# A change to a kernel

A Trainium2 kernel in raw Bass. Each change is traced through the code before it is run; then its result is given, and at the end why.

## The inputs

From the reference program:

~~~python
kernel_name = 'mk_conv_attn_hybrid_d2_conv_nchw128_r2_a4537f'
~~~

The reference program's inputs, by name, type and shape:

~~~text
x: float32 [4, 64, 32, 32]
L0_conv_ln1_w: float32 [64]
L0_conv_ln1_b: float32 [64]
L0_conv_qkv_w: float32 [192, 64]
L0_conv_proj_w: float32 [64, 64]
L0_conv_proj_b: float32 [64]
L0_conv_ln2_w: float32 [64]
L0_conv_ln2_b: float32 [64]
L0_conv_fc1_w: float32 [128, 64]
L0_conv_fc1_b: float32 [128]
L0_conv_fc2_w: float32 [64, 128]
L0_conv_fc2_b: float32 [64]
L1_attn_Wq: float32 [512, 64]
L1_attn_Wk: float32 [512, 64]
L1_attn_Wv: float32 [512, 64]
L1_attn_Wu: float32 [64, 512]
L1_attn_bu: float32 [64]
L1_ffn_W: float32 [64, 64]
L1_ffn_V: float32 [64, 64]
L1_ffn_gamma: float32 [64]
L1_ffn_beta: float32 [64]
~~~

## The kernel

This version passes the check below. Parts that the changes do not touch are left out, as marked.

~~~python
from contextlib import ExitStack
import concourse.bass as bass
from concourse import mybir
F32 = mybir.dt.float32
BF16 = mybir.dt.bfloat16
I32 = mybir.dt.int32
ALU = mybir.AluOpType
ACT = mybir.ActivationFunctionType
AX_X = mybir.AxisListType.X
P = 128
B, C, N = 4, 64, 1024
HALF = N // 2
H0 = 4
HD = C // H0
HP = P // H0
KT = N // P
PARTS = 3
RUNS = (((0, 0), (1, 1)), ((0, 1), (0, 2)), ((1, 0), (2, 0)))
TERMS = sum(len(r) for r in RUNS)
KQ = TERMS * HD
QT = KT // 2
ROWS = H0 * QT
PIECES = ROWS * 2
UNITS = KT * 2
H1 = 8
W = 32
TQ = 4
TG = HALF // TQ
NG = P // (H1 * TQ)
GU = TG // NG
GK = W + TQ
BLOCKS = HALF // W
BK = 2 * W
BQ = H1 * W
PAD = W - 1
XW = HALF + W
WX_PARTS = B + 1
STAGES = 4
TOKS = 2
PAIRS = BLOCKS // 2
PPS = PAIRS // STAGES
PPT = PAIRS // TOKS
UPS = GU // STAGES
UPB = UPS // 2
RC = HALF // STAGES
GSEL = 2
UPG = GU // GSEL
UQ = NG * TQ
M1_ROWS = GSEL * PARTS * UPG
MASKED = -1e30
L = 8
CH = HALF // L
RUNNERS = 2
BR = B // RUNNERS
COLS = BR * CH
PASSES = 2
WARM = 1 + (PASSES - 1) * L
NORM_CUTS = (0, 1, 3, L - 1, L)
ALL_PASSES = 2 * CH
START_TOL = 2.0 ** -18
GRAM_LIMIT = 4.0
VECTORS = ["ln1_w", "ln1_b", "proj_b", "ln2_w", "ln2_b", "fc1_b", "fc2_b", "attn_b", "gamma", "beta"]
FIRST = {"mean_c": P, "center": P, "vectors": len(VECTORS)}
SECOND = {"wq": P, "wk": P, "wv": P}
HEADS = {"wk_heads": P, "wq_heads": P}
REST = {"ident": P, "mean_all": P, "shift_half": P, "den_select": P, "window_mask": UPB * 2 * GK + P,
        "block_ones": C, "unit_tokens": P, "part_scale": 4, "wproj": C, "wproj_c": P, "wfc1": 2 * P, "wfc2": C, "w_in": P, "v_rec": P}
EARLY = {"w1q": H1 * C, "w1k": H1 * C, "w1v": H1 * C, "w1u": H1 * C, "unit_select": UPG * P}
def layernorm_stages(b, which, i=0):
    return [(n, b, which, i) for n in ("ln_mean", "ln_square", "ln_var", "ln_scale")]
def project_stages(b):
    return [*layernorm_stages(b, 1), ("project", b), ("split", b), ("project_v", b)]
def max_stages(b, half, units, done=0):
    pieces = [("max_piece", b, half, i) for i in range(done, PIECES)]
    per = -(-len(pieces) // (units - 1))
    out = [pieces[i * per:(i + 1) * per] for i in range(units - 1)]
    return out + [[("max_neg", b, half), ("max_rows", b, half), ("max_parts", b, half)]]
def mlp_stages(b):
    return [("den", b), ("den_exp", b), ("o_norm", b, 0), ("o_norm", b, 1), ("proj", b), *layernorm_stages(b, 2), ("fc1", b), ("fc2", b)]
def merged(main, other, start=0):
    room = [ROOM.get(name, 1.0) for name, *_ in other]
    cost = [0.0 if i < start else COST.get(name, 1.0) for i, (name, *_) in enumerate(main)]
    out, done, total, through = [], 0, 0.0, 0.0
    for x, c in zip(main, cost):
        out.append(x)
        through += c
        while done < len(other) and total + room[done] <= sum(room) * through / sum(cost) + 1e-6:
            if not through:
                break
            total += room[done]
            out.append(other[done])
            done += 1
    return out + other[done:]
UNIFY_CUT = 3
MAX_UNITS = 7
VALUES_AFTER = 4
MAX_EARLY = 4
FIRST_GAP = 3
COST = {"scores": 1.71, "values": 1.77, "max_piece": 0.62}
def unify_parts(b):
    return 2 if b == B - 1 else 1
def out_stages(b, i):
    return [*layernorm_stages(b, 4, i), ("wx", b, i)]
def window_stages(b):
    out = [("keys", b), ("round", b)]
    for h in range(H1):
        out.append(("queries", b, h))
        if h:
            out.append(("round_query", b, h - 1))
    out += [("tokens", b, 0), ("round_query", b, H1 - 1)] + [("tokens", b, r) for r in range(1, TOKS)]
    for r in range(STAGES):
        out += [("windows", b, r), ("win_max", b, r)]
    out += [("win_rows", b), ("win_parts", b), ("blk_scores", b, 0)]
    for r in range(STAGES):
        if r + 1 < STAGES:
            out.append(("blk_scores", b, r + 1))
        out += [("blk_den", b, r), ("blk_pv", b, r), ("blk_out", b, r)]
    unify = [[("unify", b, h, i) for h in range(0, H1, 2)] for i in range(unify_parts(b))]
    if len(unify) > 1:
        at = out.index(("blk_out", b, UNIFY_CUT)) + 1
        first = unify[0] + out_stages(b, 0)
        out[at:] = merged(out[at:], first)
    return out + unify[-1]
def rest_stages(b):
    return [*mlp_stages(b), *layernorm_stages(b, 3), *window_stages(b), *out_stages(b, 0)]
def attend_stages(b):
    out = []
    for half in range(2):
        if half == 0:
            ahead = max_stages(b, 1, MAX_UNITS, 0 if b else MAX_EARLY)
        else:
            ahead = max_stages(b + 1, 0, MAX_UNITS) if b + 1 < B else []
        ahead += [[]] * (KT - len(ahead))
        for j in range(KT):
            u = half * KT + j
            pieces = ahead[j]
            for h in range(H0):
                out += [("scores", b, u, h), *pieces[len(pieces) * h // H0:len(pieces) * (h + 1) // H0]]
                if u and h + 1 == VALUES_AFTER:
                    out.append(("values", b, u - 1))
    return out + [("values", b, UNITS - 1)]
ROOM = {"ln_mean": 4.11, "ln_square": 1.1, "ln_var": 2.94, "ln_scale": 1.52, "den": 1.74, "den_exp": 0.55,
        "o_norm": 5.57, "proj": 2.66, "fc1": 4.2, "fc2": 3.08, "keys": 0.9, "round": 1.3, "round_query": 0.64,
        "queries": 1.0, "tokens": 0.22, "windows": 2.36, "win_max": 0.74, "win_rows": 0.69, "win_parts": 3.81,
        "blk_scores": 1.51, "blk_den": 1.0, "blk_pv": 2.57, "blk_out": 1.5, "unify": 0.49, "wx": 1.38}
LAST_CUT = 1
PRODUCTS_AT = 16
def order_of_stages():
    norm, (project, split, project_v) = project_stages(0)[:4], project_stages(0)[4:]
    pieces = [("max_piece", 0, 0, i) for i in range(PIECES)]
    out = [*norm, ("direct", 0), project, *pieces[:H0], split, project_v]
    for i in range(H0, PIECES, H0):
        out += pieces[i:i + H0]
        if i >= PRODUCTS_AT:
            out += [("products", k) for k in range((i - PRODUCTS_AT) // H0 * 2, (i - PRODUCTS_AT) // H0 * 2 + 2)]
    out += [*max_stages(0, 0, 2)[-1], *(("max_piece", 0, 1, i) for i in range(MAX_EARLY))]
    for b in range(B):
        main = attend_stages(b)
        first = project_stages(b + 1) if b < B - 1 else []
        other = rest_stages(b - 1) if b else []
        start = FIRST_GAP * len(first)
        if first:
            main[:start] = [y for i, x in enumerate(main[:start])
                            for y in ([x, first[i // FIRST_GAP]] if i % FIRST_GAP == FIRST_GAP - 1 else [x])]
            start += len(first)
        if b + 1 == B:
            cut = other.index(("blk_scores", b - 1, LAST_CUT))
            end = other.index(("ln_mean", b - 1, 4, 0))
            other, late, norm = other[:cut], other[cut:end], other[end:end + 4]
        out += [*([("masks",)] if b == 1 else []), *merged(main, other, start)]
    early = mlp_stages(B - 1)
    out += merged(late, early)
    for x, y in zip(norm, layernorm_stages(B - 1, 3)):
        out += [x, y]
    return out + [("wx", B - 2, 0), *window_stages(B - 1), *out_stages(B - 1, 1)]
def build(nc, a, out):
    with ExitStack() as ctx:
        def sb(name, shape, dt=F32):
            return ctx.enter_context(nc.sbuf_tensor(name, shape, dt))
        def sem(name):
            return ctx.enter_context(nc.semaphore(name))
        pack = {n: sb("s_" + n, [P, sum(cols.values())]) for n, cols in (("first", FIRST), ("second", SECOND), ("rest", REST))}
        zs = sb("zs", [P, TG * H1 * TQ])
        pack["early"] = zs[:, 0:sum(EARLY.values())]
        x3 = sb("x3", [P, B, HALF])
        pack["heads"] = x3[:, 0, 0:sum(HEADS.values())]
        t = {}
        for which, cols in (("first", FIRST), ("second", SECOND), ("heads", HEADS), ("rest", REST), ("early", EARLY)):
            at = 0
            for n, width in cols.items():
                t[n] = pack[which][:, at:at + width]
                at += width
        v = {n: t["vectors"][:, i:i + 1] for i, n in enumerate(VECTORS)}
        for n in ("w1q", "w1k", "w1v", "w1u"):
            t[n] = t[n].rearrange("p (h m) -> p h m", h=H1)
        t["wfc1"] = t["wfc1"].rearrange("p (a m) -> p a m", a=2)
        t["unit_select"] = t["unit_select"][0:M1_ROWS + UQ, :].rearrange("p (u m) -> p u m", u=UPG)
        v_cross = t["unit_tokens"]
        eps = sb("eps", [P, 1])
        unit_sel = sb("unit_sel", [M1_ROWS + UQ, UPG, P], BF16)
        win_mask = sb("win_mask", [P, UPB * 2 * GK + P], BF16)
        abd = sb("abd", [P, H1, P])
        gbd = sb("gbd", [P, H1, P])
        zeros16 = abd[:, :, :].rearrange("p h m -> p (h m)").bitcast(BF16)
        ones16 = unit_sel[:, :, :].rearrange("p u m -> p (u m)")
        X = sb("X", [P, B, HALF])
        ln_q = sb("ln_q", [P, HALF])
        ln_l = sb("ln_l", [P, HALF])
        ln_r = sb("ln_r", [P, HALF])
        x_ln = sb("x_ln", [P, HALF])
        qk_bias = sb("qk_bias", [P, 2, 2])
        v_bias = sb("v_bias", [P, 1])
        fc1_bias = sb("fc1_bias", [P, 1])
        proj_bias = sb("proj_bias", [P, 1])
        qk_part = sb("qk_part", [P, 2, PARTS, HALF], BF16)
        hi_rows, mid_rows, lo_rows = (qk_part[:, :, r, :] for r in range(PARTS))
        qk_rest = sb("qk_rest", [P, 2, HALF])
        QX_all = [sb(f"QX{i}", [P, 2, H0, HALF], BF16) for i in range(2)]
        KX_all = [sb(f"KX{i}", [P, 2, H0, HALF], BF16) for i in range(2)]
        QX = [x[0:KQ + PARTS, :, :, :] for x in QX_all]
        KX = [x[0:KQ + PARTS, :, :, :] for x in KX_all]
        VT = [sb(f"VT{i}", [P, KT, H0, HP]) for i in range(2)]
# ... lines 223 to 266 left out
        T = ctx.enter_context(nc.psum_tensor("T", [P, 3, 512], F32))
        O = ctx.enter_context(nc.psum_tensor("O", [P, 512], F32))
        R = ctx.enter_context(nc.psum_tensor("R", [P, 4, 512], F32))
        scratch = nc.dram_tensor("qk_scratch", [B, 2, 2, PARTS, HD, H0, HALF], BF16, kind="Internal").ap()
        names = """x0_in first_in second_in heads_in x_in rest_in early_in fills pool_fills unit_sel_done abd_mm gbd_mm abd_done
            ln_ctr ln_sq ln_var ln_log ln_rstd ln_norm
            bias_mm bias_done direct_mm k_direct q_direct fold_mm fold_done qk_mm v_mm qk_hi qk_rst qk_mid qk_lo qk_dram qk_in v_copied
            max_mm max_red negmax negmax_t mx_h mx_r mx_m mx_done shift_in
            st_mm exp_done pv_mm o_copied den_in den_mm den_log rden_done den_prod rden_new o_normed proj_mm x1_done
# ... lines 276 to 283 left out
        def half_rows(h):
            return slice(h * C, (h + 1) * C)
        def block_of(pair, odd):
            return pair // 2 * 4 + pair % 2 + 2 * odd
        def qk_rows(q, half):
            return half_rows(q ^ half)
        def bias_bank(half):
            return (R[:, 3, :], O[:, :])[half]
        timeline = order_of_stages()
        lns = [a for name, *a in timeline if name == "ln_mean"]
        def ln_no(b, which, i=0):
            return lns.index([b, which, i])
        def ln_cols(b, which, i):
            r0, r1 = unify_rounds(b, i) if which == 4 else (0, STAGES)
            return slice(r0 * RC, r1 * RC)
        def ln_in(b, which, i):
            return {1: X[:, b, :], 2: x1[:, :], 3: x2s[b % 2][:, :], 4: x3[:, b, :]}[which][:, ln_cols(b, which, i)]
        def apart(b, which=2):
            return b == B - 1 and which in (2, 3)
        def ln_bufs(b, which, i=0):
            return {n: x[:, ln_cols(b, which, i)] for n, x in (last_ln if apart(b, which) else own_ln).items()}
        def ln_bank(b, which, i, k):
            if apart(b, which):
                bank = T[:, k, :]
            elif which == 4 and i + 1 < unify_parts(b):
                bank = R[:, 3 - k, :]
            elif which == 4 and b == B - 1:
                bank = T[:, k, :]
            else:
                bank = R[:, k, :]
            return bank[:, ln_cols(b, which, i)]
        def chunks(b, i):
            c = ln_cols(b, 4, i)
            return slice(c.start // L, c.stop // L)
        def wx_bank(b, i):
            return R[:, 2 if i + 1 < unify_parts(b) else 1, :][:, ln_cols(b, 4, i)]
        def ln_dst(b, which, i=0):
            if which < 3:
                return x_ln[:, :]
            if which == 3:
                return xn
            return ln_bufs(b, which, i)["ln_d"] if (b, which) == (B - 2, 4) else xh[:, ln_cols(b, which, i)]
        def pair(b):
            return T[:, 0:2, :] if apart(b) else R[:, 0:2, :]
        def single(b):
            return T[:, 2, :] if apart(b) else R[:, 0, :]
        QK_READS = sum(len(r) // len({term[q] for term in r}) for r in RUNS for q in range(2))
        def head_rows(h):
            return slice(h * HP, h * HP + HD)
        def direct_bank(q, half):
            return T[:, 1, :] if q == 0 else (T[:, 0, :], O[:, :])[half]
        def max_place(b, half, i):
            if (b, half) == (0, 0):
                rest, h = divmod(i, H0)
                nt, kh = divmod(rest, 2)
            else:
                h, rest = divmod(i, QT * 2)
                nt, kh = divmod(rest, 2)
            return h, nt, kh
        def v_bank(b):
            return R[:, 2 if b < 2 else 0, :]
        def recip_bufs(b):
            return (last_rlog, last_rden, last_rstep) if apart(b) else (rlog[:, :, :], rden[:, :, :], rstep[:, :, :])
        def dens(b):
            return pair(b) if apart(b) else den_sb[:, :, :]
        def unify_rounds(b, i):
            return (0, STAGES) if unify_parts(b) == 1 else ((0, UNIFY_CUT), (UNIFY_CUT, STAGES))[i]
        def ring_count(name, b, *rest):
            if name == "scores":
                return "exp_done", (b * UNITS + rest[0]) * H0 + rest[1] + 1
            if name == "max_piece":
                return "max_red", (2 * b + rest[0]) * PIECES + rest[1] + 1
            return "mx_r", 2 * b + rest[0] + 1
        banks = [T[:, 0, :], T[:, 1, :], T[:, 2, :], R[:, 3, :], R[:, 0, :], R[:, 1, :], R[:, 2, :]]
        OWN, LENT = (0, 1, 2), (3, 6)
        ring, ring_free, lent_free, norm_free = {}, {}, {}, []
        def plan_ring():
            shared, owner, turn = (*OWN, 3), {}, {}
            for at, (name, b, *rest) in enumerate((*a, None)[:max(2, len(a))] for a in timeline):
# ... lines 363 to 367 left out
                elif item == ("ln_mean", 2, 1, 0):
                    shared = (*OWN, *LENT)
                    norm_free.extend((owner[4], owner[5]))
                elif name == "blk_scores" and rest == [0]:
                    shared, lent_free[b] = OWN, [owner[i] for i in LENT]
                elif name == "blk_den" and rest == [STAGES - 1]:
                    shared = (*OWN, *LENT)
                    for i in LENT:
# ... lines 376 to 381 left out
        def unify_bank(b, i, odd):
            return R[:, (2 if i + 1 < unify_parts(b) else 0) + odd, :]
        def s1_bank(b, r):
            return T[:, 0:2, :] if b == B - 1 and r % 2 else R[:, 2:4, :]
        def den1_bank(b, r):
            return R[:, 0:2, :]
        def pv1_bank(b, r):
            return [T[:, 2, :], O[:, :]] if b == B - 1 else [R[:, 0, :], R[:, 1, :]]
        def win_bank(b, r):
            return R[:, 2:4, :] if b == B - 1 and r % 2 == 0 else R[:, 0:2, :]
        def z_banks(b):
            return 4 if b == B - 1 else 2
        def z_cast_of(h):
            return (z16[:, :, h, :].rearrange("p (i t) q -> p i t q", i=BLOCKS),
                    z[:, :, h, :].rearrange("p i (t q) -> p i t q", q=TQ))
        def z_copies(b, h):
            bank = R[:, h % z_banks(b), :].rearrange("p (i q) -> p i q", q=W)
            if h % 2 == 0:
                return [(z[:, :, h, :], bank)]
            return [(z[half_rows(half), :, h, :], bank[half_rows(1 - half), :, :]) for half in range(2)]
        def rden1(b, r):
            return last_rden if b == B - 1 and r % 2 else rden[:, :, :]
        def rnn_bank(step, i):
            bank = (T[:, 0, :], T[:, 1, :], T[:, 2, :], R[:, 3, :])[2 * i + step % 2]
            return bank[:, 0:COLS].rearrange("p (b c) -> p b c", b=BR)
        own_ln = {"ln_d": den_sb[:, 0, :], "ln_q": ln_q[:, :], "ln_l": ln_l[:, :], "ln_r": ln_r[:, :]}
        def run(stages):
            for name, *args in timeline:
                if name in stages:
                    stages[name](*args)
        block = ctx.enter_context(nc.Block())
        @block.sync
        def _(sp):
            def load_x(b0, b1, signal):
                for half in range(2):
                    sp.dma_start(X[half_rows(half), b0:b1, :],
                                 a["x"][b0:b1, :, half * HALF:(half + 1) * HALF].rearrange("b c n -> c b n")).then_inc(g[signal], 16)
# ... lines 419 to 424 left out
            def relayout(b):
# ... lines 426 to 434 left out
                for run_ in RUNS:
                    for q, dst in enumerate((QX[b % 2], KX[b % 2])):
                        parts = sorted({term[q] for term in run_})
                        p0, n = parts[0], len(parts)
                        for again in range(len(run_) // n):
                            at = row + again * HD
                            sp.dma_start(dst[at:at + n * HD, :, :, :].rearrange("p a h n -> p a (h n)"),
                                         scratch[b, :, q, p0:p0 + n].rearrange("a r d h n -> (r d) a (h n)")
                                         ).then_inc(g["qk_in"], 16)
                    row += len(run_) * HD
            def shift_rows(b, half):
                sp.wait_ge(g["mx_done"], 2 * b + half + 1)
                sp.dma_start(QX[b % 2][KQ:KQ + PARTS, half, :, :].rearrange("p h (t n) -> p (h t) n", n=P),
                             mx_part[:, :]).then_inc(g["shift_in"], 16)
            def spread_den(b, u):
                half, j = divmod(u, KT)
                if j < KT - 1 or apart(b):
                    return
                sp.wait_ge(g["o_copied"], 2 * b + half + 1)
                for h in range(H0):
                    sp.dma_start(den_sb[h * HP:h * HP + HD, half, :], o_sb[h * HP + HD:(h + 1) * HP, half, :]).then_inc(g["den_in"], 16)
            run({"split": relayout, "max_parts": shift_rows, "values": spread_den})
            def store():
                for half in range(2):
                    sp.dma_start(out[:, :, half * HALF:(half + 1) * HALF].rearrange("b c n -> c b n"),
                                 res[half_rows(half), :, :]).then_inc(g["out_done"], 16)
# ... lines 461 to 470 left out
        def _(pool):
# ... lines 472 to 480 left out
            pool.wait_ge(g["pool_fills"], 6)
            def round_query(b, h):
                n = b * H1 + h
                if b == B - 1:
                    if h % 2:
                        return
                    n = b * H1 + h // 2
                pool.wait_ge(g["z_copied"], b * H1 + h + 1)
                if n:
                    pool.wait_ge(g["z_cast"], n)
                if b and h == 0:
                    pool.wait_ge(g["fin_mm"], b)
                nc.gpsimd.tensor_copy(*z_cast_of(h)).then_inc(g["z_cast"], 1)
            def split(b):
                for half in range(2):
                    pool.wait_ge(g["qk_rst"], 2 * b + half + 1)
                    nc.gpsimd.tensor_copy(mid_rows[:, half, :], qk_rest[:, half, :]).then_inc(g["qk_mid"], 1)
                for half in range(2):
                    pool.wait_ge(g["qk_mid"], 2 * b + half + 1)
                    last = nc.gpsimd.tensor_tensor(lo_rows[:, half, :], qk_rest[:, half, :], mid_rows[:, half, :], ALU.subtract)
                last.then_inc(g["qk_lo"], 1)
            run({"round_query": round_query, "split": split})
            pool.wait_ge(g["unit_sel_done"], 1)
            nc.gpsimd.memset(v_cross, 0.0).then_inc(g["cross_zero"], 1)
            pool.wait_ge(g["cross_zero"], 1)
            nc.gpsimd.tensor_copy(v_cross[half_rows(0), half_rows(1)], t["v_rec"][half_rows(0), half_rows(0)]).then_inc(g["cross_done"], 1)
        @block.tensor
        def _(pe):
            mm = nc.tensor.matmul
            def keep_clock(n, src=zeros16, bank=T[:, 2, :]):
                for _ in range(n):
                    mm(bank, src[:, 0:P], src[:, 0:512], start=True, stop=True)
            def in_columns(bank, left, right):
                for j in range(0, P, 32):
                    last = mm(bank[j:j + 32, :], left[:, j:j + 32], right, start=True, stop=True)
                return last
            def ln_mean(b, which, i):
                if which == 1 and b >= 3:
                    pe.wait_ge(g["wx_copied"], b - 2)
                elif which == 1 and b:
                    pe.wait_ge(g["qk_rst"], 2 * b)
                    pe.wait_ge(g["x_in"], 32)
                    if b == 1:
                        pe.wait_ge(g["fold_done"], 3)
                    elif b == 2:
                        for free in norm_free:
                            pe.wait_ge(g[free[0]], free[1])
                elif which == 2:
                    pe.wait_ge(g["x1_done"], b + 1)
                elif which == 3:
                    pe.wait_ge(g["x2_done"], b + 1)
                elif which == 4:
                    pe.wait_ge(g["x3_done"], b + 1 + i)
                in_columns(ln_bank(b, which, i, 0), t["center"], ln_in(b, which, i)).then_inc(g["ln_ctr"], 1)
            def ln_var(b, which, i):
                if which == 1 and b < 1:
                    keep_clock(2)
                pe.wait_ge(g["ln_sq"], ln_no(b, which, i) + 1)
                in_columns(ln_bank(b, which, i, 1), t["mean_c"], ln_bufs(b, which, i)["ln_q"]).then_inc(g["ln_var"], 1)
            def direct(b):
                keep_clock(4)
                pe.wait_ge(g["heads_in"], 16)
                pe.wait_ge(g["second_in"], 16)
                for half in range(2):
                    for q, w in enumerate(("wq", "wk")):
                        mm(bias_bank(half)[qk_rows(q, half), 0:1], t[w][half_rows(half), half_rows(half)], v["ln1_b"][half_rows(half), :],
                           start=True, stop=True)
                for q, w in enumerate(("wq_heads", "wk_heads")):
                    last = mm(bias_bank(q)[:, 1:2], t[w][half_rows(0), :], v["ln1_b"][half_rows(0), :], start=True, stop=True)
                last.then_inc(g["bias_mm"], 1)
                keep_clock(4)
                pe.wait_ge(g["ln_norm"], ln_no(b, 1) + 1)
                for q, half in ((1, 0), (0, 0), (1, 1)):
                    if half:
                        pe.wait_ge(g["bias_done"], 2)
                    mm(direct_bank(q, half), t[("wq_heads", "wk_heads")[q]][half_rows(half), :], x_ln[half_rows(half), :],
                       start=True, stop=True).then_inc(g["direct_mm"], 1)
            def project(b):
                pe.wait_ge(g["ln_norm"], ln_no(b, 1) + 1)
                for half in range(2):
                    for q, w in enumerate(("wq", "wk")):
                        last = mm(R[qk_rows(q, half), half, :], t[w][half_rows(half), half_rows(half)], x_ln[half_rows(half), :],
                                  start=True, stop=True)
                    last.then_inc(g["qk_mm"], 1)
            def project_v(b):
                if b == 1:
                    pe.wait_ge(g["abd_done"], 4)
                elif b >= 2:
                    pe.wait_ge(g["qk_rst"], 2 * b + 1)
                for j in range(QT):
                    last = mm(v_bank(b)[:, j * P:(j + 1) * P], x_ln[:, j * P:(j + 1) * P], t["wv"], start=True, stop=True)
                last.then_inc(g["v_mm"], 1)
            def max_piece(b, half, i):
                h, nt, kh = max_place(b, half, i)
                if (b, half) == (0, 0):
                    if i == 0:
                        pe.wait_ge(g["k_direct"], 1)
                        pe.wait_ge(g["q_direct"], 1)
                    elif i == H0:
                        pe.wait_ge(g["k_direct"], 2)
                elif i == 0:
                    pe.wait_ge(g["qk_in"], 16 * QK_READS * (b + 1))
                free = ring_free["max_piece", b, half, i]
                if free:
                    pe.wait_ge(g[free[0]], free[1])
                tokens_, keys_ = slice(nt * P, (nt + 1) * P), slice(kh * HALF, (kh + 1) * HALF)
                if (b, half) == (0, 0):
                    sides = q_heads[head_rows(h), tokens_], k_heads[head_rows(h), keys_]
                else:
                    sides = QX[b % 2][0:KQ, half, h, tokens_], KX[b % 2][0:KQ, kh, h, :]
                in_columns(ring["max_piece", b, half, i], *sides).then_inc(g["max_mm"], 1)
            def max_rows(b, half):
                pe.wait_ge(g["negmax"], 2 * b + half + 1)
                free = ring_free["max_rows", b, half]
                if free:
                    pe.wait_ge(g[free[0]], free[1])
                mm(ring["max_rows", b, half][0:PARTS * ROWS, 0:P], neg_max[:], t["ident"],
                   start=True, stop=True).then_inc(g["negmax_t"], 1)
            def scores(b, u, h):
                half, j = divmod(u, KT)
                if j == 0 and h == 0:
                    pe.wait_ge(g["shift_in"], 16 * (2 * b + half + 1))
                free = ring_free["scores", b, u, h]
                if free:
                    pe.wait_ge(g[free[0]], free[1])
                in_columns(ring["scores", b, u, h], KX[b % 2][:, j // QT, h, j % QT * P:(j % QT + 1) * P], QX[b % 2][:, half, h, :]).then_inc(g["st_mm"], 1)
            def values(b, u):
                half, j = divmod(u, KT)
                n = b * UNITS + u
                if u == 0:
                    pe.wait_ge(g["v_copied"], b + 1)
                if n == 0:
                    pe.wait_ge(g["abd_done"], 4)
                elif j == 0:
                    pe.wait_ge(g["o_copied"], 2 * b + half)
                pe.wait_ge(g["exp_done"], H0 * (n + 1))
                for h in range(H0):
                    last = mm(O[h * HP:(h + 1) * HP, :], VT[b % 2][:, j, h, :], probs[:, u % 2, h, :],
                              start=(j == 0), stop=(j == KT - 1))
                last.then_inc(g["pv_mm"], 1)
            def den(b):
                if not apart(b):
                    return
                pe.wait_ge(g["o_copied"], 2 * (b + 1))
                for half in range(2):
                    last = mm(pair(b)[:, half, :], t["den_select"], o_sb[:, half, :], start=True, stop=True)
                last.then_inc(g["den_mm"], 1)
            def proj(b):
                if b + 2 < B:
                    pe.wait_ge(g["qk_rst"], 2 * (b + 3))
                    pe.wait_ge(g["v_copied"], b + 3)
                elif not apart(b):
                    pe.wait_ge(g["wx_copied"], b)
                for half in range(2):
                    pe.wait_ge(g["o_normed"], 2 * b + half + 1)
                    last = mm(single(b)[half_rows(half), :], t["wproj"], o_norm[:, half, :], start=True, stop=True)
                last.then_inc(g["proj_mm"], 1)
            def fc1(b):
                pe.wait_ge(g["ln_norm"], ln_no(b, 2) + 1)
                for half in range(2):
                    last = mm(pair(b)[:, half, :], t["wfc1"][half_rows(half), half, :], x_ln[half_rows(half), :], start=True, stop=True)
                last.then_inc(g["fc1_mm"], 1)
            def fc2(b):
                pe.wait_ge(g["gelu_done"], b + 1)
                for half in range(2):
                    last = mm(single(b)[half_rows(half), :], t["wfc2"], hid[:, half, :], start=True, stop=True)
                last.then_inc(g["fc2_mm"], 1)
            def keys(b):
                if b == B - 1:
                    keep_clock(3, ones16)
            def queries(b, h):
                if h == 0:
                    pe.wait_ge(g["ln_norm"], ln_no(b, 3) + 1)
                    if b == B - 1:
                        pe.wait_ge(g["wx_copied"], b)
                if h % 2:
                    return
                if h >= z_banks(b):
                    pe.wait_ge(g["z_copied"], b * H1 + h - z_banks(b) + 2)
                    if b == B - 1:
                        pe.wait_ge(g["z_moved"], (h - z_banks(b)) // 2 + 1)
                for odd in range(2):
                    for half in range(2):
                        last = mm(R[half_rows(half ^ odd), (h + odd) % z_banks(b), :], abd[half_rows(half), h + odd, half_rows(half)],
                                  xn[half_rows(half), :], start=True, stop=True)
                    last.then_inc(g["z_mm"], 1)
            def tokens(b, r):
                pe.wait_ge(g["z_copied"], b * H1 + H1 - z_banks(b) + 1 + r)
                if b == B - 1:
                    pe.wait_ge(g["z_moved"], 2 + r)
                if r == 0:
                    pe.wait_ge(g["xp_pad"], b + 1)
                for k in range(PPT):
                    first = block_of(r * PPT + k, 0) * W
                    last = nc.tensor.transpose(R[:, r, k * P:(k + 1) * P], xp[:, first:first + P], t["ident"])
                last.then_inc(g["tok_mm"], 1)
            def windows(b, r):
                if r == 0:
                    pe.wait_ge(g["xbd_cast"], b + 1)
                    pe.wait_ge(g["z_cast"], H1 * (b + 1) - (H1 // 2 if b == B - 1 else 0))
                    if b == B - 1:
                        pe.wait_ge(g["z_cast_odd"], H1 // 2)
                if b < B - 1:
                    pe.wait_ge(*((g["sw_max"], b * STAGES + r) if r else (g["tok_copied"], (b + 1) * TOKS)))
                elif r == 1:
                    pe.wait_ge(g["tok_copied"], (b + 1) * TOKS)
                elif r:
                    pe.wait_ge(g["sw_max"], b * STAGES + r - 1)
                for k in range(2):
                    bank = win_bank(b, r)[:, k, :]
                    for gi in range(NG):
                        rows = slice(gi * 32, (gi + 1) * 32)
                        mm(bank[rows, 0:UPB * 2 * GK], win_mask[:, UPB * 2 * GK:][:, rows], win_mask[:, 0:UPB * 2 * GK], start=True, stop=False)
                    for i in range(UPB):
                        for gi in range(NG):
                            tg = ((r * 2 + k) * UPB + i) * NG + gi
                            last = mm(bank[gi * 32:(gi + 1) * 32, i * 2 * GK:(i + 1) * 2 * GK], z16[:, tg, :, :],
                                      xbd16[:, :, tg * TQ:tg * TQ + GK], start=False, stop=(i == UPB - 1))
                last.then_inc(g["sw_mm"], 1)
            def win_rows(b):
                if b == B - 1:
                    keep_clock(3, ones16)
                pe.wait_ge(g["m1_rep"], b + 1)
                by_head = t["ident"].rearrange("p (g h q) -> p h g q", g=NG, h=H1)
                for gs in range(GSEL):
                    last = mm(R[0:M1_ROWS, 0, gs * P:(gs + 1) * P], neg_m1[:, gs, :, :], by_head, start=True, stop=True)
                last.then_inc(g["m1_t"], 1)
            def blk_scores(b, r):
                n = b * STAGES + r
                if r == 0:
                    if b == B - 1:
                        keep_clock(7, ones16)
                    pe.wait_ge(g["m1_done"], b + 1)
                    for free in lent_free[b]:
                        pe.wait_ge(g[free[0]], free[1])
                elif b + 1 < B:
                    pe.wait_ge(g["p1_exp"], n)
                elif r >= 2:
                    pe.wait_ge(g["p1_exp"], n - 1)
                s1 = s1_bank(b, r)
                for half in range(2):
                    for k in range(PPS):
                        i = r * PPS + k
                        by_head = s1[:, half, k * BQ:(k + 1) * BQ].rearrange("p (h q) -> p h q", h=H1)
                        for uu in range(2):
                            mm(by_head[:, :, uu * UQ:(uu + 1) * UQ], unit_sel[:, (i % 4) * 4 + uu * 2 + half, :], m1_part[:, i // 4, :],
                               start=(k == 0 and uu == 0), stop=False)
                for k in range(PPS):
                    for odd in range(2):
# ... lines 730 to 734 left out
            def blk_den(b, r):
                n = b * STAGES + r
                pe.wait_ge(g["p1_exp"], n + 1)
                if b == B - 1 and r:
                    pe.wait_ge(g["den1_log"], n)
                elif r:
                    pe.wait_ge(g["y1_done"], n)
                for half in range(2):
                    for odd in range(2):
                        last = mm(den1_bank(b, r)[half_rows(half), odd, :], t["block_ones"][half_rows(odd), :], p1[half_rows(odd), r % 2, half, :],
                                  start=True, stop=True)
                last.then_inc(g["den1_mm"], 1)
# ... lines 747 to 759 left out
            def unify(b, h0, i):
                r0, r1 = unify_rounds(b, i)
                if h0 == 0:
                    pe.wait_ge(g["y1_done"], b * STAGES + r1)
                for odd in range(2):
                    for half in range(2):
                        last = mm(unify_bank(b, i, odd)[half_rows(odd ^ half), r0 * RC:r1 * RC], gbd[half_rows(half), h0 + odd, half_rows(half)],
                                  y1[half_rows(half), h0 + odd, r0 * RC:r1 * RC], start=(h0 == 0), stop=(h0 + 2 == H1))
                if h0 + 2 == H1:
                    last.then_inc(g["fin_mm"], 1)
            def wx_(b, i):
                if i == 1:
                    keep_clock(3, ones16)
                pe.wait_ge(g["ln_norm"], ln_no(b, 4, i) + 1)
                mm(wx_bank(b, i), t["w_in"], ln_dst(b, 4, i), start=True, stop=True).then_inc(g["wx_mm"], 1)
# ... lines 775 to 809 left out
            def rnn_step(step, i, done, n):
                bank = rnn_bank(step, i)
                prev = ys[:, step - 1] if step else y0
                mm(bank, t["ident"], wx[:, step, i * BR:(i + 1) * BR, :], start=True, stop=False)
                if n is not None:
                    pe.wait_ge(done, n)
                return mm(bank, t["v_rec"], prev[:, i * BR:(i + 1) * BR, :], start=False, stop=True)
            def rnn_start(i, n):
                bank, ends = rnn_bank(0, i), ys[:, L - 1, i * BR:(i + 1) * BR, :]
                pe.wait_ge(g["y_done"], n)
                mm(bank[:, :, 1:CH], t["v_rec"], ends[:, :, 0:CH - 1], start=True, stop=False)
                mm(bank[:, :, 0], v_cross, ends[:, :, CH - 1], start=False, stop=False)
                return mm(bank, t["ident"], wx[:, 0, i * BR:(i + 1) * BR, :], start=False, stop=True)
            pe.wait_ge(g["cross_done"], 1)
            for ps in range(PASSES):
                for step in range(L):
                    if ps == 0 and step in NORM_CUTS:
                        pe.wait_ge(g["bn_done"], NORM_CUTS.index(step) + 1)
                    for i in range(RUNNERS):
                        n = (ps * L + step) * RUNNERS + i + 1
                        last = rnn_step(step, i, g["y_done"], n) if step else rnn_start(i, n)
                        last.then_inc(g["pre_mm"], 1)
                    if ps and step == 0:
                        mm(R[:, 0, 0:B], t["shift_half"], ys[:, L - 1, :, CH - 1], start=True, stop=True).then_inc(g["ends_mm"], 1)
            pe.wait_ge(g["y_done"], (1 + PASSES * L) * RUNNERS)
# ... lines 835 to 850 left out
        def _(act):
            A = nc.scalar.activation
            def direct(b):
                act.wait_ge(g["bias_done"], 2)
                for half in range(2):
                    act.wait_ge(g["direct_mm"], 1 + 2 * half)
                    A(k_heads[:, half * HALF:(half + 1) * HALF], direct_bank(1, half), ACT.Identity, bias=qk_bias[:, 1, 1:2]).then_inc(g["k_direct"], 1)
            def ln_square(b, which, i):
                act.wait_ge(g["ln_ctr"], ln_no(b, which, i) + 1)
                A(ln_bufs(b, which, i)["ln_q"], ln_bank(b, which, i, 0), ACT.Square).then_inc(g["ln_sq"], 1)
            def ln_var(b, which, i):
                buf = ln_bufs(b, which, i)
                act.wait_ge(g["ln_var"], ln_no(b, which, i) + 1)
                A(buf["ln_l"], ln_bank(b, which, i, 1), ACT.Ln, bias=eps[:, 0:1]).then_inc(g["ln_log"], 1)
                act.wait_ge(g["ln_log"], ln_no(b, which, i) + 1)
                A(buf["ln_r"], buf["ln_l"], ACT.Exp, scale=-0.5).then_inc(g["ln_rstd"], 1)
            def project(b):
                if b:
                    act.wait_ge(g["qk_dram"], 64 * b)
                for half in range(2):
                    act.wait_ge(g["qk_mm"], 2 * b + half + 1)
                    A(hi_rows[:, half, :], R[:, half, :], ACT.Identity, bias=qk_bias[:, half, 0:1]).then_inc(g["qk_hi"], 1)
            def project_v(b):
                act.wait_ge(g["v_mm"], b + 1)
                if b == 0:
                    act.wait_ge(g["pool_fills"], 3)
                if b >= 2:
                    act.wait_ge(g["pv_mm"], UNITS * (b - 1))
                for half in range(2):
                    last = A(VT[b % 2][:, half * QT:(half + 1) * QT, :, 0:HD],
                             v_bank(b).rearrange("p (j a h d) -> p a j h d", j=QT, a=2, h=H0)[:, half], ACT.Copy)
                last.then_inc(g["v_copied"], 1)
            def scores(b, u, h):
                n = b * UNITS + u
                if n >= 2 and h == 0:
                    act.wait_ge(g["pv_mm"], n - 1)
                act.wait_ge(g["st_mm"], H0 * n + h + 1)
                A(probs[:, u % 2, h, :], ring["scores", b, u, h], ACT.Exp, scale=HD ** -0.5).then_inc(g["exp_done"], 1)
            def den(b):
                if apart(b):
                    act.wait_ge(g["den_mm"], 1)
                else:
                    act.wait_ge(g["den_in"], 16 * 2 * H0 * (b + 1))
                A(recip_bufs(b)[0], dens(b), ACT.Ln).then_inc(g["den_log"], 1)
            def den_exp(b):
                act.wait_ge(g["den_log"], b + 1)
                if b and not apart(b):
                    act.wait_ge(g["y1_done"], STAGES * b)
                A(recip_bufs(b)[1], recip_bufs(b)[0], ACT.Exp, scale=-1.0).then_inc(g["rden_done"], 1)
            def fc1(b):
                act.wait_ge(g["fc1_mm"], b + 1)
                A(hid[:, :, :], pair(b), ACT.Gelu, bias=fc1_bias[:, 0:1]).then_inc(g["gelu_done"], 1)
                nc.scalar.preload_act_table_set("natural_log_exp_and_others")
            def queries(b, h):
                act.wait_ge(g["z_mm"], b * H1 + h + 1)
                for dst, ps in z_copies(b, h)[:1 if b == B - 1 else 2]:
                    last = A(dst, ps, ACT.Copy)
                last.then_inc(g["z_copied"], 1)
            def blk_scores(b, r):
                n = b * STAGES + r
                act.wait_ge(g["s1_mm"], n + 1)
                if n >= 2:
                    act.wait_ge(g["pv1_mm"], n - 1)
                A(p1[:, r % 2, :, :], s1_bank(b, r), ACT.Exp).then_inc(g["p1_exp"], 1)
            def blk_den(b, r):
                n = b * STAGES + r
                act.wait_ge(g["den1_mm"], n + 1)
                if r and b == B - 1:
                    act.wait_ge(g["rden1_done"], n)
                A(rlog[:, :, :], den1_bank(b, r), ACT.Ln).then_inc(g["den1_log"], 1)
                act.wait_ge(g["den1_log"], n + 1)
                if r >= 2 or (r and b + 1 < B):
                    act.wait_ge(g["y1_done"], n - (b == B - 1))
                A(rden1(b, r), rlog[:, :, :], ACT.Exp, scale=-1.0).then_inc(g["rden1_done"], 1)
            def wx_(b, i):
                act.wait_ge(g["wx_mm"], b + 1 + i)
                A(wx[:, :, b, chunks(b, i)], wx_bank(b, i).rearrange("p (c s) -> p s c", s=L), ACT.Copy).then_inc(g["wx_copied"], 1)
# ... lines 928 to 955 left out
            def states(step, i):
                return A(ys[:, step, i * BR:(i + 1) * BR, :], rnn_bank(step, i), ACT.Sigmoid)
# ... lines 958 to 961 left out
            for ps in range(PASSES):
                for step in range(L):
                    if ps and step == L - 1:
                        act.wait_ge(g["y0_done"], 1)
                    for i in range(RUNNERS):
# ... lines 967 to 977 left out
        def _(dve):
            TT, TS, STT = nc.vector.tensor_tensor, nc.vector.tensor_scalar, nc.vector.scalar_tensor_tensor
            def masks():
                dve.wait_ge(g["early_in"], 16)
                dve.wait_ge(g["rest_in"], 16)
                nc.vector.tensor_copy(win_mask[:], t["window_mask"])
                for gs in range(GSEL):
                    nc.vector.tensor_copy(m1_part[M1_ROWS:M1_ROWS + UQ, gs, :], t["unit_tokens"][M1_ROWS:M1_ROWS + UQ, :])
                nc.vector.tensor_copy(unit_sel[:], t["unit_select"]).then_inc(g["unit_sel_done"], 1)
            def ln_scale(b, which, i):
                buf = ln_bufs(b, which, i)
                dve.wait_ge(g["ln_rstd"], ln_no(b, which, i) + 1)
                if which == 3 and b:
                    dve.wait_ge(g["s1_mm"], STAGES * b)
                dst, centered = ln_dst(b, which, i), ln_bank(b, which, i, 0)
                if which < 3:
                    last = STT(dst, centered, v[f"ln{which}_w"], buf["ln_r"], ALU.mult, ALU.mult)
                else:
                    last = TT(dst, centered, buf["ln_r"], ALU.mult)
                last.then_inc(g["ln_norm"], 1)
            def direct(b):
                dve.wait_ge(g["bias_mm"], 1)
                for half in range(2):
                    nc.vector.tensor_copy(qk_bias[:, half, :], bias_bank(half)[:, 0:2]).then_inc(g["bias_done"], 1)
                dve.wait_ge(g["bias_done"], 2)
                dve.wait_ge(g["direct_mm"], 2)
                TS(q_heads[:], direct_bank(0, 0), qk_bias[:, 0, 1:2], None, ALU.add).then_inc(g["q_direct"], 1)
            def project(b):
                if b:
                    dve.wait_ge(g["qk_lo"], b)
                    rest_of_parts(b)
            def split(b):
                if b == 0:
                    rest_of_parts(b)
            def rest_of_parts(b):
                for half in range(2):
                    dve.wait_ge(g["qk_hi"], 2 * b + half + 1)
                    STT(qk_rest[:, half, :], R[:, half, :], qk_bias[:, half, 0:1], hi_rows[:, half, :], ALU.add, ALU.subtract).then_inc(g["qk_rst"], 1)
            def max_piece(b, half, i):
                h, nt, kh = max_place(b, half, i)
                row, n = h * QT + nt, (2 * b + half) * PIECES + i
                dve.wait_ge(g["max_mm"], n + 1)
                nc.vector.tensor_reduce(part_max[:, row, kh:kh + 1], ring["max_piece", b, half, i], AX_X, ALU.max).then_inc(g["max_red"], 1)
            def max_neg(b, half):
                dve.wait_ge(g["max_red"], (2 * b + half + 1) * PIECES)
                for p in range(PARTS):
                    last = nc.vector.tensor_reduce(neg_max[:, p, :], part_max[:, :, :], AX_X, ALU.max, negate=True)
                last.then_inc(g["negmax"], 1)
            def max_rows(b, half):
                hn = 2 * b + half
                dve.wait_ge(g["negmax_t"], hn + 1)
                rows = ring["max_rows", b, half][0:PARTS * ROWS, 0:P]
                nc.vector.tensor_copy(mx_hi[:], rows).then_inc(g["mx_h"], 1)
                dve.wait_ge(g["mx_h"], hn + 1)
                STT(mx_rest[:], mx_hi[:], t["part_scale"][0:PARTS * ROWS, 2:3], rows, ALU.mult, ALU.add).then_inc(g["mx_r"], 1)
            def max_parts(b, half):
                hn = 2 * b + half
                dve.wait_ge(g["mx_r"], hn + 1)
                nc.vector.tensor_copy(mx_mid[:], mx_rest[:]).then_inc(g["mx_m"], 1)
                dve.wait_ge(g["mx_m"], hn + 1)
                if hn:
                    dve.wait_ge(g["shift_in"], 16 * hn)
                STT(mx_part[:], mx_mid[:], t["part_scale"][0:PARTS * ROWS, 3:4], mx_rest[:], ALU.mult, ALU.add).then_inc(g["mx_done"], 1)
            def values(b, u):
                half, j = divmod(u, KT)
                if j < KT - 1:
                    return
                dve.wait_ge(g["pv_mm"], b * UNITS + u + 1)
                if b:
                    dve.wait_ge(g["o_normed"], 2 * b)
                nc.vector.tensor_copy(o_sb[:, half, :], O[:]).then_inc(g["o_copied"], 1)
            def o_norm_(b, half):
                if half == 0:
                    dve.wait_ge(g["rden_done"], b + 1)
                n = 2 * b + half + 1
                _, first, step = (x[:, half, :] for x in recip_bufs(b))
                TT(step, dens(b)[:, half, :], first, ALU.mult).then_inc(g["den_prod"], 1)
                dve.wait_ge(g["den_prod"], n)
                STT(step, step, 2.0, first, ALU.subtract, ALU.mult, reverse0=True).then_inc(g["rden_new"], 1)
                dve.wait_ge(g["rden_new"], n)
                TT(o_norm[:, half, :], o_sb[:, half, :], step, ALU.mult).then_inc(g["o_normed"], 1)
            def proj(b):
                dve.wait_ge(g["proj_mm"], b + 1)
                if b == 0:
                    dve.wait_ge(g["fold_done"], 3)
                STT(x1[:], single(b), proj_bias[:], X[:, b, :], ALU.add, ALU.add).then_inc(g["x1_done"], 1)
            def fc2(b):
                dve.wait_ge(g["fc2_mm"], b + 1)
                STT(x2s[b % 2][:], single(b), v["fc2_b"], x1[:], ALU.add, ALU.add).then_inc(g["x2_done"], 1)
            def keys(b):
                dve.wait_ge(g["ln_norm"], ln_no(b, 3) + 1)
                nc.vector.tensor_copy(xp[C:P, 0:PAD], xp[0:C, HALF:HALF + PAD]).then_inc(g["xp_pad"], 1)
            def round_keys(b):
                dve.wait_ge(g["xp_pad"], b + 1)
                for half in range(2):
                    last = nc.vector.tensor_copy(xbd16[half_rows(half), half, :], xp[half_rows(half), :])
                last.then_inc(g["xbd_cast"], 1)
            def round_query(b, h):
                if b < B - 1 or h % 2 == 0:
                    return
                dve.wait_ge(g["z_copied"], b * H1 + h + 1)
                dve.wait_ge(g["z_moved"], h // 2 + 1)
                if h == 1:
                    dve.wait_ge(g["fin_mm"], b)
                nc.vector.tensor_copy(*z_cast_of(h)).then_inc(g["z_cast_odd"], 1)
            def queries(b, h):
                if b == B - 1 and h % 2:
                    dve.wait_ge(g["z_mm"], b * H1 + h + 1)
                    nc.vector.tensor_copy(*z_copies(b, h)[1]).then_inc(g["z_moved"], 1)
            def tokens(b, r):
                dve.wait_ge(g["tok_mm"], b * TOKS + r + 1)
                nc.vector.tensor_copy(x_tok[:, r * PPT:(r + 1) * PPT, :],
                                      R[:, r, :].rearrange("p (k m) -> p k m", m=P)).then_inc(g["tok_copied"], 1)
            def win_max(b, r):
                dve.wait_ge(g["sw_mm"], b * STAGES + r + 1)
                slots = neg_m1[:, r * GSEL // STAGES, 0, :].rearrange("p (r k s) -> p r k s", k=2, s=2 * UPB)[:, r % (STAGES // GSEL)]
                nc.vector.tensor_reduce(slots, win_bank(b, r)[:, :, 0:UPB * 2 * GK].rearrange("p k (s n) -> p k s n", n=GK), AX_X, ALU.max,
                                        negate=True).then_inc(g["sw_max"], 1)
                if r + 1 < STAGES:
                    return
                dve.wait_ge(g["sw_max"], STAGES * (b + 1))
                nc.vector.tensor_copy(neg_m1[:, :, 1, :], neg_m1[:, :, 0, :])
                nc.vector.tensor_copy(neg_m1[:, :, 2, :], neg_m1[:, :, 0, :]).then_inc(g["m1_rep"], 1)
            rows1 = slice(0, PARTS * 2 * UPG)
            def win_rows(b):
                dve.wait_ge(g["m1_t"], b + 1)
                ps = R[rows1, 0, 0:GSEL * P].rearrange("p (g n) -> p g n", g=GSEL)
                nc.vector.tensor_copy(m1_hi[:], ps).then_inc(g["m1_h"], 1)
                dve.wait_ge(g["m1_h"], b + 1)
                STT(m1_rest[:], m1_hi[:], t["part_scale"][rows1, 0:1], ps, ALU.mult, ALU.add).then_inc(g["m1_r"], 1)
            def win_parts(b):
                dve.wait_ge(g["m1_r"], b + 1)
                nc.vector.tensor_copy(m1_mid[:], m1_rest[:]).then_inc(g["m1_m"], 1)
                dve.wait_ge(g["m1_m"], b + 1)
                STT(m1_part[rows1, :, :], m1_mid[:], t["part_scale"][rows1, 1:2], m1_rest[:], ALU.mult, ALU.add).then_inc(g["m1_done"], 1)
            def blk_out(b, r):
                n = b * STAGES + r
                dve.wait_ge(g["rden1_done"], n + 1)
                dve.wait_ge(g["pv1_mm"], n + 1)
                for odd in range(2):
                    cols = y1[:, :, r * RC:(r + 1) * RC].rearrange("p h (a k q) -> p k a h q", k=PPS, a=2)[:, :, odd]
                    last = TT(cols, pv1_bank(b, r)[odd].rearrange("p (k h q) -> p k h q", k=PPS, h=H1),
                              rden1(b, r)[:, odd, :].rearrange("p (k h q) -> p k h q", k=PPS, h=H1), ALU.mult)
                last.then_inc(g["y1_done"], 1)
            def wx_part(b, i):
                dve.wait_ge(g["wx_copied"], b + 1 + i)
                nc.vector.bn_stats(bn_parts[:, b + i, :], wx[:, :, b, chunks(b, i)]).then_inc(g["bn_part"], 1)
            def unify(b, h0, i):
                if h0 + 2 < H1:
                    return
                r0, r1 = unify_rounds(b, i)
                dve.wait_ge(g["fin_mm"], b + 1 + i)
                cols = slice(r0 * RC, r1 * RC)
                STT(x3[:, b, cols], unify_bank(b, i, 0)[:, cols], v["attn_b"], x2s[b % 2][:, cols], ALU.add, ALU.add).then_inc(g["x3_even"], 1)
                dve.wait_ge(g["x3_even"], b + i + 1)
                for half in range(2):
                    rows = half_rows(half)
                    last = TT(x3[rows, b, cols], x3[rows, b, cols], unify_bank(b, i, 1)[half_rows(1 - half), cols], ALU.add)
                last.then_inc(g["x3_done"], 1)
# ... lines 1137 to 1164 left out
            def result(step):
                return TT(res[:].rearrange("p b (c s) -> p b c s", s=L)[:, :, :, step], ys[:, step],
                          x3[:].rearrange("p b (c s) -> p b c s", s=L)[:, :, :, step], ALU.add)
            def new_starts(dst, last_sem):
                nc.vector.tensor_copy(dst[:, :, 1:CH], ys[:, L - 1, :, 0:CH - 1])
                nc.vector.tensor_copy(dst[:, :, 0], R[:, 0, 0:B]).then_inc(last_sem, 1)
# ... lines 1171 to 1204 left out
def kernel(**inputs):
# ... lines 1206 to 1210 left out
    def both(m):
        o = np.zeros((2 * m.shape[0], 2 * m.shape[1]), m.dtype)
        o[:m.shape[0], :m.shape[1]] = m
        o[m.shape[0]:, m.shape[1]:] = m
        return o
    def twice(x):
        return np.concatenate([x, x])
# ... lines 1218 to 1226 left out
    for q in range(TQ):
        arr["window_mask"][q, :UPB * 2 * GK] = np.tile(np.where((k >= q) & (k - q < W), 0.0, MASKED), UPB * 2)
# ... lines 1229 to 1247 left out
    for n, i in (("wq_heads", 0), ("wk_heads", 1)):
        heads = np.zeros((C, H0, HP), f)
        heads[:, :, :HD] = wqkv[i * C:(i + 1) * C].T.reshape(C, H0, HD)
        arr[n] = np.tile(heads.reshape(C, P), (2, 1))
# ... lines 1252 to 1261 left out
    def padded(m):
        return np.concatenate([m, np.zeros_like(m)])
# ... lines 1264 to 1280 left out
    for n in arrays:
        aps[n] = nc.dram_tensor(n, arrays[n].shape, mybir.dt.from_np(arrays[n].dtype), kind="ExternalInput").ap()
    out = nc.dram_tensor("result", (B, C, N), F32, kind="ExternalOutput").ap()
# ... lines 1284 to 1287 left out
~~~

## The check

Each version is built for the chip and then run in the instruction-level simulator with its race detector on. The run must end, and the outputs must be finite and agree with the reference within bounds. A version can fail by a data race, a semaphore race, a deadlock, NaN or inf, wrong values, a read of memory that it has not written, or a refusal by the build. The simulator fills memory that was never written with NaN and refuses most reads of bytes that still belong to an earlier tile.

## Change 1, to the kernel above

~~~diff
--- before.py
+++ after.py
@@ -94,7 +94,7 @@
 UNIFY_CUT = 3
 MAX_UNITS = 7
 VALUES_AFTER = 4
-MAX_EARLY = 4
+MAX_EARLY = 0
 FIRST_GAP = 3
 COST = {"scores": 1.71, "values": 1.77, "max_piece": 0.62}
 def unify_parts(b):
@@ -598,6 +598,8 @@
                    start=True, stop=True).then_inc(g["negmax_t"], 1)
             def scores(b, u, h):
                 half, j = divmod(u, KT)
+                if u == 0 and h == 0:
+                    pe.wait_ge(g["qk_in"], 16 * QK_READS * (b + 1))
                 if j == 0 and h == 0:
                     pe.wait_ge(g["shift_in"], 16 * (2 * b + half + 1))
                 free = ring_free["scores", b, u, h]
~~~

### Trace

1. Hunk 1 sets `MAX_EARLY` from 4 to 0. It is read by `order_of_stages` (pieces of (0,1) placed before attention) and `attend_stages` (`done` of `max_stages`). It moves `max_piece` stages, and so ring banks, `max_mm` and `max_red` positions. Hunk 2 adds to PE `scores`, at u=0 and h=0, a wait on `qk_in` for `16 * QK_READS * (b + 1)`.

2. Are all pieces of (0,1) still issued once, in order? `range(MAX_EARLY)` is now empty. `max_stages(0, 1, 7, 0)` has PIECES = 16*2 = 32, per = ceil(32/6) = 6, giving lists of 6,6,6,6,6,2 and then neg/rows/parts: seven lists, padded to KT = 8. Before, 28 pieces gave 5,5,5,5,5,3. The DVE count `(2 * b + half) * PIECES + i + 1` runs 33 to 64 in order, and `max_neg` waits for 64. Nothing is lost or doubled.

3. Who guarded the `QX[0]` and `KX[0]` reads of `scores(0,0,0)`? Formerly `max_piece(0,1,0)` stood in front with `elif i == 0: pe.wait_ge(g["qk_in"], ...)`. It now follows `scores(0,0,0)`: unit 0 is s,p,s,p,p,s,p,s,p,p. Pieces of (0,0) read `q_heads` and `k_heads` and never wait on `qk_in`. `shift_in` covers only rows 96 to 98. So the added wait is essential.

4. Is its value right? `QK_READS`: run 1 gives 1+1, run 2 gives 2+1, run 3 gives 1+2, total 8. `relayout` issues the same eight transfers, each adding 16. The threshold for b=0 is 128, the full total, so all rows 0 to 95 of both operands have landed. The Trainium skill's DMA page says that only the full increment proves landing; this wait takes it.

5. Could batch b+1's increments fill this count? `relayout(b+1)` follows `split(b+1)`, which needs `qk_mm` from PE `project(b+1)`. In batch 0 the merged order puts `ln_mean(1,1)` after three main items, and `project(1)` after fifteen. Both PE waits at 128 (scores, then piece 0) precede them. For b=1..3 the `scores(b,0,0)` wait opens that batch's attention, before `project(b+1)`; an identical threshold was already met by `max_piece(b,0,0)`. No foreign increment can satisfy it.

6. Can the new wait block for ever? Before it PE has issued `project(0)` and `project_v(0)`. SP runs `relayout(0)` from `split`, ahead of `shift_rows(0,0)` from `max_parts`. The printed producers are ACT `qk_hi`, DVE `qk_rst` and Pool `qk_mid`/`qk_lo`, all earlier in the timeline. Some `relayout` waits are left out, but the same total was awaited at nearly the same PE point, so the dependency is not new.

7. Does the longer unit 0 reorder batch 1's projection? `first` has 7 stages, start = 21. Unit 0 now has 10 items and unit 1 has 11, so `values(0,0)` is index 20, formerly 18. `split(1)` comes after index 17 and `project_v(1)` after 20. So `values(0,0)` still lies between them. `scores(0,2,0)` moves from before `project_v(1)` to after it. It uses its ring bank and shares no operand with `project_v`, which uses R2 under its `abd_done` wait.

8. Ring banks: `ring` and `ring_free` are built from the new timeline, and each user waits on the owner recorded in `ring_free`, if there is one. Initially four banks are shared; entry 33 (after 32 pieces and `max_rows`) is now `scores(0,0,0)` instead of a piece. If its bank had a piece, `max_red` frees it; if `max_rows`, `mx_r` does. Part of `plan_ring` is left out, so the enabling of banks 4 to 6 is not visible; printed readers use owners and not fixed counts.

9. `part_max`, `neg_max`: `max_neg(0,0)` reads `part_max` before the first (0,1) reduce, with `max_rows` and `max_parts` between on DVE. `neg_max` is rewritten at unit 6, long after DVE waited on `negmax_t` for its PE read. This gap only widened.

10. `probs` and exp: `exp(u,0)` waits `pv_mm >= n-1`, and `values(u-2)` is issued right after `scores(u-1,3)` and any pieces attached to it. Those pieces wait only for earlier bank owners. `shift_in >= 32` at `scores(0,8,0)` follows unit 6, which holds `max_parts(0,1)`. No cycle forms.

11. Forecast: no fault was met. The riskiest access is the unguarded `QX[0]`/`KX[0]` read by `scores(0,0,0)`, closed by the added `pe.wait_ge(g["qk_in"], 16 * QK_READS * (b + 1))`. The residual risk is the unseen part of `plan_ring`. A pass is expected.

Verdict before the run: it passes the check (chance of passing: 91 in 100).

### Result

The version passed the check.

## Why change 1 passed

A near version failed with a data race:

~~~text
RaceCondition: Single-core race (core 0)
READ(QX0) without proper synchronization with prior op WRITE(QX0) that updates qk_in to 16, but this READ only waited on qk_in >= 0. The prior op is SDMA packets on HWDGE queue of SP (qSPDynamicHW) engines 0,1,2,3,4,5,6,7,8,9,10,11,12,13,14,15 (#12 on engine 0).
Prior Instruction I-66 :  SP DMACopy wait:S[qk_dram]>=64 out=[dt.bfloat16@QX0_set:[[4096, 32], [2048, 2], [1, 2048]]] in=[dt.bfloat16@qk_scratch_set:[[2048, 32], [196608, 2], [1, 2048]]] queue=qSPDynamicHW mode=Copy oob_is_err=True cce_op=AluOpType.bypass single_packet=False ant_dge_precooked=True  update:S[qk_in]+=16
[cut]
~~~

From that version to this one:

~~~diff
--- before.py
+++ after.py
@@ -599,4 +599,6 @@
             def scores(b, u, h):
                 half, j = divmod(u, KT)
+                if u == 0 and h == 0:
+                    pe.wait_ge(g["qk_in"], 16 * QK_READS * (b + 1))
                 if j == 0 and h == 0:
                     pe.wait_ge(g["shift_in"], 16 * (2 * b + half + 1))
~~~

`scores(0, 0, 0)` on PE reads `QX[0]` and `KX[0]`, whose rows 0 to 95 are filled by the eight transfers of `relayout(0)`. With `MAX_EARLY = 4`, `max_piece(0, 1, 0)` stood before it and waited on `qk_in` at 16 * 8 * 1 = 128. With `MAX_EARLY = 0` that piece follows `scores(0, 0, 0)`. The (0, 0) pieces use `q_heads` and `k_heads` without that wait, and `shift_in` tracks only the write of QX rows 96 to 98.

The added `pe.wait_ge(g["qk_in"], 16 * QK_READS * (b + 1))` restores the full count before the read. Batch 1's transfers cannot fill it, because they depend on `project(1)`, which PE issues later.

The near version lacks exactly this wait. Its message names a READ of QX0 that "only waited on qk_in >= 0" and I-66, an SP copy into 32 rows of QX0 that raises `qk_in` to 16. That fits the Q copy of the first run. The reading instruction is not printed; it is likely the first matmul of `scores(0, 0, 0)`.

The deciding rule comes from the Trainium skill's DMA page: data has landed only at the full increment, and nothing orders DMAs across engines. Thus the later `shift_in` transfer on SP does not prove that the earlier ones have landed. The message agrees.

On a chip. No chip run of this version is shown, and a pass in the simulator leaves that open.

The trace in hindsight. The forecast was right. Steps 3 and 4 decided it: the guard moved behind its first dependent read, and the added wait takes all eight transfers, 128 in total. Step 9 is false in "This gap only widened": between `max_rows(0, 0)` and `max_neg(0, 1)` there were 4 + 28 = 32 pieces before and there are 32 now, with the same scores, so the gap is unchanged; the `negmax_t` wait named there still protects `neg_max`. Steps 6 and 8 rested partly on left-out lines of `relayout` and `plan_ring`. The pass settles those doubts for the simulator: no deadlock and no ring race was reported.

To carry over. When a schedule constant moves a stage that carries a first-use DMA wait, find which later reads on that engine relied on it, and check that the new first reader waits for the full count of every transfer into its operands.
